# A change to a kernel

A Trainium2 kernel in raw Bass. Each change is traced through the code before it is run; then its result is given, and at the end why.

## The inputs

From the reference program:

~~~python
kernel_name = 'mk_seq_postln_d1_jaxref_r8_89a4b8'
~~~

The reference program's inputs, by name, type and shape:

~~~text
L0_attn_x: float32 [32, 256, 128]
L0_attn_Wq: float32 [16, 128, 64]
L0_attn_Wk: float32 [16, 128, 64]
L0_attn_Wv: float32 [16, 128, 64]
L0_attn_bq: float32 [16, 64]
L0_attn_bk: float32 [16, 64]
L0_attn_bv: float32 [16, 64]
L0_attn_Wo: float32 [1024, 128]
L0_attn_bo: float32 [128]
L0_ffn_gamma: float32 [128]
L0_ffn_beta: float32 [128]
L0_ffn_router_w: float32 [8, 128]
L0_ffn_W1: float32 [8, 128, 512]
L0_ffn_W2: float32 [8, 512, 128]
~~~

## The kernel

This version passes the check below. Parts that the changes do not touch are left out, as marked.

~~~python
from contextlib import ExitStack
import concourse.bass as bass
from concourse import mybir
F32 = mybir.dt.float32
F32R = mybir.dt.float32r
BF16 = mybir.dt.bfloat16
U32 = mybir.dt.uint32
I32 = mybir.dt.int32
ALU = mybir.AluOpType
ACT = mybir.ActivationFunctionType
AX = mybir.AxisListType
P = 128
# ... lines 13 to 16 left out
TOP = 2
BLOCKS = 2
ROWS = BLOCKS * P
WBUFS = 4
LATER = 71
SILU_FROM = 6
FBUFS = 6
EARLY = 11
FIRST_LOAD, LOAD_EVERY = 37, 3
ROUNDER = 8388608.0
YBUFS = 4
FIN = 4
NO_TOKEN = 1e6
def postln_block(nc, x, wq, wk, wv, bq, bk, bv, wo, bo, gamma, beta, router_wt, w1, w2, out):
    SEQS, S, D = x.shape
# ... lines 32 to 36 left out
    HID = w1.shape[1] // E
    CH = HID // P
    assert (S, D, DH, E, CH, TILES) == (256, P, 64, PAIRS, 4, 2)
# ... lines 40 to 42 left out
    TOKENS = SEQS * S
    CAP = TOKENS + ROWS
    TAIL = ROWS + 3 * S
    LINE = D + 5
    TOK, SLOT, GATE, MORE, KEEP = D, D + 1, D + 2, D + 3, D + 4
    NJ = (TOP * TOKENS + E * (ROWS - 1)) // ROWS
    COUNTED = 12
    NJ1 = -(-(TOP * COUNTED * S - E * (ROWS - 1)) // ROWS)
    STEPS_PER_EXPERT = -(-TOKENS // ROWS)
    FINS = TOKENS // P // FIN
# ... lines 53 to 55 left out
    SEQS_PER_FIN = FIN * P // S
    load_at = [FIRST_LOAD + LOAD_EVERY * f for f in range(EARLY)] + [66, 68, 70]
# ... lines 58 to 61 left out
    y_tok = nc.dram_tensor("y_tok", (TOP * TOKENS, D), F32, kind="Internal").ap()
    with ExitStack() as ctx:
# ... lines 64 to 67 left out
        def sem(name):
            return ctx.enter_context(nc.semaphore(name))
        f_y = sb("f_y", [P, FINS, TOP, FIN * D])
        early_use = f_y[:].rearrange("p f k d -> p (f k d)")
        f_buf = early_use[:, 0:FBUFS * TOP * FIN * D].rearrange("p (f k d) -> p f k d", f=FBUFS, k=TOP)
# ... lines 73 to 95 left out
        wo_sb = sb("wo_sb", [P, PAIRS, D])
        wo_hi = sb("wo_hi", [P, PAIRS, D], F32R)
        wo_lo = sb("wo_lo", [P, PAIRS, D], F32R)
# ... lines 99 to 107 left out
        bo_sb = sb("bo_sb", [P, D])
        gamma_sb = sb("gamma_sb", [P, 1])
        beta_sb = sb("beta_sb", [P, 1])
        ident = sb("ident", [P, P])
# ... lines 112 to 122 left out
        eps_sb = sb("eps_sb", [P, FIN])
        neg_half = sb("neg_half", [P, FIN])
        neg_one = sb("neg_one", [P, FIN])
        neg_two = sb("neg_two", [P, TILES])
        x_raw = sb("x_raw", [P, 2, TILES, D])
        xb = sb("xb", [P, TILES, D])
# ... lines 129 to 135 left out
        res = sb("res", [P, TILES, D])
# ... lines 137 to 155 left out
        r_idxf = sb("r_idxf", [P, TILES, TOP])
        chosen = sb("chosen", [P, TILES, TOP, E])
# ... lines 158 to 160 left out
        slot_part = sb("slot_part", [P, TILES, TOP, E])
        slot_four = sb("slot_four", [P, TILES * TOP, E // 2])
        slot_two = sb("slot_two", [P, TILES * TOP, E // 4])
        slot_f = sb("slot_f", [P, TILES, TOP])
        slot_now = sb("slot_now", [P, 2, TILES * TOP], I32)
        gates = sb("gates", [P, TILES, TOP])
# ... lines 167 to 211 left out
        f_stats = sb("f_stats", [P, FIN, 6])
        f_mv = sb("f_mv", [P, 2, FIN, 2])
        f_a = sb("f_a", [P, 2, FIN])
        f_r = sb("f_r", [P, 2, FIN])
        f_negmean = sb("f_negmean", [P, 2, FIN])
        f_shift = sb("f_shift", [P, 2, FIN])
        g_stats = sb("g_stats", [P, FIN, 6])
        g_mv = sb("g_mv", [P, 2, FIN, 2])
        g_a = sb("g_a", [P, 2, FIN])
        g_r = sb("g_r", [P, 2, FIN])
        ps_s = psum("ps_s", [P, 2, 2, 512])
        ps_a = psum("ps_a", [P, 2, 512])
        ps_b = psum("ps_b", [P, 512])
# ... lines 225 to 312 left out
        m_xlo_done = sem("m_xlo_done")
        m_tanh_done = sem("m_tanh_done")
        m_h_done = sem("m_h_done")
        m_silu_done = sem("m_silu_done")
        m_rows_done = sem("m_rows_done")
        m_second_done = sem("m_second_done")
        m_dest_done = sem("m_dest_done")
        m_extra_done = sem("m_extra_done")
        m_gate_done = sem("m_gate_done")
        m_scale_done = sem("m_scale_done")
        m_keep_done = sem("m_keep_done")
        m_y_sent = [sem("m_y_sent_%d" % i) for i in range(YBUFS)]
        f_y_loaded = [sem("f_y_loaded_%d" % i) for i in range(FINS)]
        f_sum_ready = sem("f_sum_ready")
        f_stats_done = sem("f_stats_done")
        f_mv_done = sem("f_mv_done")
        f_a_done = sem("f_a_done")
# ... lines 330 to 335 stand in the diff
        g_mv_done = sem("g_mv_done")
        g_a_done = sem("g_a_done")
        g_r_done = sem("g_r_done")
        g_out_done = sem("g_out_done")
        diag_done = sem("diag_done")
        table_ready = sem("table_ready")
        block = ctx.enter_context(nc.Block())
        def expert_out(j, i):
            return (ps_b if j % 2 == 0 else ps_a[:, 1])[:, i * P:(i + 1) * P]
        def logits_at(n):
            if n < SEQS:
                return ps_s[:, 1, 0, 384:384 + TILES * E]
            return ps_a[:, 1, 0:TILES * E] if n == SEQS else ps_f[:, 256:256 + TILES * E]
        def ranks_at(n):
            return ps_s[:, 1, 0, 384:384 + (TILES + 1) * E] if n < SEQS else ps_f[:, 384:384 + (TILES + 1) * E]
        def outputs_at(s):
            return ps_b if s % 2 == 0 or s == LAST - 1 else ps_f
        def second_v_at(count):
            return ps_b if count == SEQS * 4 else ps_f
        def projection_at():
            return ps_f[:, S:S + TILES * D].rearrange("p (i d) -> p i d", i=TILES)
        def hidden_at(j, half):
            return ps_s[:, j % 2, half, :].rearrange("p (c t) -> p c t", c=2)
        def wait_units(engine, j, half):
            if j < SILU_FROM:
                engine.wait_ge(m_h_done, j * 2 + half + 1)
            else:
                engine.wait_ge(m_silu_done, (j - SILU_FROM) * 2 + half + 1)
        def f_sum(f):
            return ps_s[:, f // 2 % 2, f % 2, :]
        def sequences(step):
            for n in range(SEQS):
                for q in range(QUADS):
                    step(n, q, n * QUADS + q)
        MID = range(1, SEQS)
        LATE = range(2, SEQS)
        @block.sync
        def _(sp):
            def load_x(n):
                sp.dma_start(x_raw[:, n], x[n].rearrange("(i p) d -> p i d", p=P)).then_inc(x_loaded[n], 16)
            load_x(0)
            for half in range(2):
                cols = slice(half * 512, (half + 1) * 512)
                for i, w in enumerate((wq, wk, wv)):
                    sp.dma_start(wqkv_raw[:, i, cols], w[:, cols]).then_inc(attn_w_loaded[half * 3 + i], 16)
            load_x(1)
            sp.dma_start(wo_sb[:], wo.rearrange("p (c d) -> p c d", c=PAIRS)).then_inc(wo_loaded, 16)
            sp.wait_ge(consts_ready, 1)
            sp.dma_start(queue[E * CAP:E * CAP + ROWS].rearrange("(i p) d -> p i d", p=P),
                         empty[:, 0:BLOCKS]).then_inc(spare_zeroed, 16)
            sp.dma_start(w1_raw, w1.rearrange("p (e c) -> p e c", e=E)).then_inc(w1_loaded, 16)
            sp.dma_start(m_w2[:], w2).then_inc(w2_loaded, 16)
            def step(n, q, d):
                if q == 1 and 1 <= n < SEQS - 1:
                    sp.wait_ge(xt_ready, n)
                    sp.wait_ge(xb_done, n)
                    sp.dma_start(x_raw[:, (n + 1) % 2], x[n + 1].rearrange("(i p) d -> p i d", p=P)
                                 ).then_inc(x_loaded[(n + 1) % 2], 16)
                if q == 3 and 2 <= n <= E + 1:
                    e = n - 2
                    sp.wait_ge(w1_hi_done, e + 1)
                    sp.dma_start(w1_rounded[:, e * HID:(e + 1) * HID], w1_part[:, e % 2]).then_inc(w1_stored[e % 2], 16)
                if q == 3 and n == SEQS - 2:
                    sp.wait_ge(tail_done, 1)
                    for e in range(E):
                        tail = sp.value_load(t_tail[0:1, e:e + 1], min_val=0, max_val=E * CAP - TAIL)
                        sp.dma_start(queue[bass.ds(tail, TAIL), :].rearrange("(p i) d -> p (i d)", p=P),
                                     empty[:].rearrange("p i d -> p (i d)")).then_inc(tails_zeroed, 16)
            sequences(step)
            def load_rows(j):
                buf = j % WBUFS
                if j >= WBUFS:
                    sp.wait_ge(m_xt_ready, j - WBUFS + 1)
                    sp.wait_ge(m_gate_done, j - WBUFS + 1)
                    sp.wait_ge(m_keep_done, j - WBUFS + 1)
                row = sp.value_load(tab_x[0:1, j:j + 1], min_val=0, max_val=E * CAP)
                sp.dma_start(m_x[:, buf], queue[bass.ds(row, ROWS), :].rearrange("(i p) d -> p i d", p=P)
                             ).then_inc(m_x_loaded[buf], 16)
            for par in range(2):
                sp.wait_ge(w1_stored[par], E // 2 * 16)
            sp.wait_ge(v_ready, SEQS * 4)
            for part in range(4):
                cols = slice(part * E * HID // 4, (part + 1) * E * HID // 4)
                sp.dma_start(weights[:, W1_HI:W1_LO].bitcast(F32)[:, cols], w1_rounded[:, cols]).then_inc(w1_hi_loaded, 16)
            sp.wait_ge(first_table_done, 1)
            for par in range(2):
                sp.wait_ge(tokens_sent[par], (COUNTED + 1 - par) // 2 * TILES * TOP * 16)
            load_rows(0)
            load_rows(1)
            y_parts = y_tok.rearrange("(k f p r) d -> k f p (r d)", k=TOP, p=P, f=FINS)
            out_parts = out.rearrange("s t d -> (s t) d").rearrange("(f p r) d -> f p (r d)", p=P, f=FINS)
            def load_outputs(f):
                for buf in range(YBUFS):
                    sp.wait_ge(m_y_sent[buf], ((steps_until(f) - 1 - buf) // YBUFS + 1) * BLOCKS * 16)
                if f >= FBUFS:
                    sp.wait_ge(f_out_stored[f % FBUFS], f // FBUFS * 16)
                for k in range(TOP):
                    sp.dma_start(f_buf[:, f % FBUFS, k, :], y_parts[k, f]).then_inc(f_y_loaded[f], 16)
            def store_outputs(f):
                if f < EARLY:
                    sp.wait_ge(g_out_done, f + 1)
                else:
                    sp.wait_ge(f_out_done, f + 1 - EARLY)
                sp.dma_start(out_parts[f], f_buf[:, f % FBUFS, 0, :]).then_inc(f_out_stored[f % FBUFS], 16)
            for j in range(NJ):
                if j + 2 == NJ1:
                    sp.wait_ge(table_done, 1)
                    sp.wait_ge(spare_zeroed, 16)
                    for par in range(2):
                        sp.wait_ge(tokens_sent[par], SEQS // 2 * TILES * TOP * 16)
                if j + 2 < NJ:
                    load_rows(j + 2)
                if j in load_at:
                    load_outputs(load_at.index(j))
                if j - 10 in load_at[:EARLY]:
                    store_outputs(load_at.index(j - 10))
# ... lines 452 to 463 stand in the diff
            pool.memset(mask[:], 0.0).then_inc(pool_const, 1)
            pool.memset(ones_bf[:], 1.0).then_inc(pool_const, 1)
            pool.memset(upto[:], 1.0).then_inc(pool_const, 1)
            pool.memset(empty[:], 0.0).then_inc(pool_const, 1)
            pool.iota(row_no[:], [[P, BLOCKS]], base=0, channel_multiplier=1,
                      allow_small_or_imprecise_dtypes=True)
            for par in range(2):
                pool.iota(z[:, par, :, TOK], [[P, TILES]], base=(par - 2) * S, channel_multiplier=1,
                          allow_small_or_imprecise_dtypes=True)
            pool.memset(eps_sb[:], EPS)
            pool.memset(neg_half[:], -0.5)
            pool.memset(neg_one[:], -1.0)
            pool.memset(neg_two[:], -2.0)
            pool.memset(t_limit[:], 0.0)
            pool.iota(expert_no[:], [[1, E]], base=0, channel_multiplier=0,
                      allow_small_or_imprecise_dtypes=True)
            pool.iota(expert_base[:], [[CAP, E]], base=0, channel_multiplier=0,
# ... lines 481 to 495 left out
            pool.affine_select(out=ident[:], in_=ident[:], compare_op=ALU.not_equal, fill=1.0, base=0,
# ... lines 497 to 506 left out
            def norm(n):
# ... lines 508 to 511 left out
                pool.tensor_scalar(ln_b[:], var, 1.0 + EPS, EPS * EPS, ALU.mult, ALU.add).then_inc(ln_link, 1)
                pool.tensor_tensor(ln_negmean[:], mean, neg_one[:, 0:TILES], ALU.mult).then_inc(ln_link, 1)
# ... lines 514 to 516 left out
                if n >= 3:
                    pool.wait_ge(tokens_sent[par], (n - 1 - par) * (TILES * TOP * 8))
                pool.tensor_tensor(z[:, par, :, TOK], z[:, par, :, TOK], two_seqs[:], ALU.add)
                pool.wait_ge(ln_link, link(4))
                pool.tensor_tensor(ln_shift_z[:], ln_negmean[:], ln_r12[:], ALU.mult).then_inc(ln_link, 1)
                pool.wait_ge(ln_link, link(5))
                for i in range(TILES):
                    ins = pool.tensor_scalar(z[:, par, i, 0:D], res[:, i, :], ln_r12[:, i:i + 1],
                                             ln_shift_z[:, i:i + 1], ALU.mult, ALU.add)
                ins.then_inc(z_done, 1)
                pool.tensor_tensor(ln_r1[:], ln_a[:], neg_half[:, 0:TILES], ALU.pow).then_inc(ln_link, 1)
                pool.tensor_tensor(ln_br[:], ln_b[:], ln_r12[:], ALU.mult).then_inc(ln_link, 1)
                pool.wait_ge(ln_link, link(6))
                pool.tensor_tensor(ln_r1neg[:], ln_r1[:], neg_two[:], ALU.mult).then_inc(ln_link, 1)
                pool.wait_ge(ln_link, link(8))
                pool.tensor_tensor(z[:, par, :, KEEP], ln_br[:], ln_r1neg[:], ALU.mult).then_inc(keep_done, 1)
            def slots(n):
                pool.wait_ge(ranks_done, n - 1)
                for i in range(TILES):
                    ins = pool.tensor_tensor(slot_part[:, i], chosen[:, i],
                                             slot_if[:, i].unsqueeze(1).to_broadcast([P, TOP, E]), ALU.mult)
                ins.then_inc(slot_part_done, 1)
                pool.wait_ge(slot_part_done, n - 1)
                half = slot_part[:].rearrange("p i k (a e) -> p (i k) a e", a=2)
                pool.tensor_tensor(slot_four[:], half[:, :, 0], half[:, :, 1], ALU.add).then_inc(slot_link, 1)
                pool.wait_ge(slot_link, (n - 2) * 2 + 1)
                half = slot_four[:].rearrange("p k (a e) -> p k a e", a=2)
                pool.tensor_tensor(slot_two[:], half[:, :, 0], half[:, :, 1], ALU.add).then_inc(slot_link, 1)
# ... lines 545 to 548 left out
                if n >= 4:
                    pool.wait_ge(tokens_sent[n % 2], (n - 2 - n % 2) * (TILES * TOP * 8))
# ... lines 551 to 555 left out
                pool.tensor_tensor(z[:, n % 2, :, MORE], gates[:, :, 1], gates[:, :, 0], ALU.subtract
                                   ).then_inc(slots_done, 1)
            def send_tokens(n, i):
# ... lines 559 to 564 left out
                for k in range(TOP):
                    col = i * TOP + k
# ... lines 567 to 569 left out
            def rest_of_w1(e):
                pool.wait_ge(w1_hi_done, e + 1)
                pool.tensor_tensor(weights[:, W1_LO + e * HID:W1_LO + (e + 1) * HID], w1_raw[:, e], w1_part[:, e % 2],
                                   ALU.subtract).then_inc(w1_lo_done, 1)
# ... lines 574 to 587 left out
            def rest_of_outputs(s):
                first = s % QUADS * 2
                pool.wait_ge(ot_hi_done, s + 1)
                pool.tensor_tensor(ot_lo[:, first:first + 2, :], ot[:, s % 2], ot_hi[:, first:first + 2, :].bitcast(F32),
                                   ALU.subtract).then_inc(ot_lo_done, 1)
            def split_projection():
# ... lines 594 to 596 left out
                pool.tensor_tensor(wo_lo[:], wo_sb[:], wo_hi[:].bitcast(F32), ALU.subtract).then_inc(wo_lo_done, 1)
# ... lines 598 to 634 left out
            def piece_power(f):
                par = f % 2
                pool.wait_ge(g_a_done, f + 1)
                if f >= 2:
                    pool.wait_ge(g_out_done, f - 1)
                pool.tensor_tensor(g_r[:, par], g_a[:, par], neg_half[:], ALU.pow).then_inc(g_r_done, 1)
            def rest_of_expert_weights(j):
                if j == NJ1:
                    pool.wait_ge(table_done, 1)
                pool.wait_ge(m_z_ready, (j - 1) * 2)
                col = pool.value_load(tab_w[0:1, j:j + 1], min_val=0, max_val=(E - 1) * HID)
                pool.tensor_copy(m_w1[:, j % 2, 1], weights[:, bass.ds(col + W1_LO, HID)].bitcast(F32)
                                 ).then_inc(m_w_lo_done, 1)
            for j in range(NJ):
                if LATER <= j + 2 < NJ:
                    rest_of_expert_weights(j + 2)
                if j == 9:
# ... lines 652 to 658 stand in the diff
                for i in range(BLOCKS):
                    pool.indirect_dma_start(
# ... lines 661 to 666 stand in the diff
                if f >= 2:
                    pool.wait_ge(f_out_done, f - 1)
                pool.tensor_tensor(f_r[:, par], f_a[:, par], neg_half[:], ALU.pow).then_inc(f_r_done, 1)
                pool.wait_ge(f_r_done, f + 1)
                pool.tensor_tensor(f_shift[:, par], f_negmean[:, par], f_r[:, par], ALU.mult).then_inc(f_shift_done, 1)
        @block.scalar
        def _(act):
            act.dma_start(bq_raw[:], bq).then_inc(bq_loaded, 16)
            act.dma_start(bk_sb[:], bk).then_inc(bk_loaded, 16)
            for dst, src in ((bv_sb, bv), (bo_sb, bo), (gamma_sb, gamma), (beta_sb, beta), (rw_sb, router_wt)):
                act.dma_start(dst[:], src).then_inc(small_loaded, 16)
            def evacuate_qk(d, pair):
                c = d % QUADS * 2 + pair
                act.wait_ge(qk_ready, d * 2 + pair + 1)
                act.activation(qk[:, pair, 0, :], ps_a[:, pair, 0:S], ACT.Identity, bias=bq_sb[:, c:c + 1])
                act.activation(qk[:, pair, 1, :], ps_a[:, pair, S:2 * S], ACT.Identity, bias=bk_sb[:, c:c + 1]
                               ).then_inc(qk_done, 1)
            def evacuate_second_v(count, half):
                act.wait_ge(v_ready, count)
                act.activation(v[:, 1, half * 512:(half + 1) * 512], second_v_at(count)[:], ACT.Copy).then_inc(v_second_done, 1)
# ... lines 687 to 697 left out
            def round_weights(half, i):
                cols = slice(half * 512, (half + 1) * 512)
                act.wait_ge(attn_w_loaded[half * 3 + i], 16)
                act.activation(wqkv_hi[:, i, cols], wqkv_raw[:, i, cols], ACT.Copy, scale=SCALE if i == 0 else 1.0
# ... lines 702 to 725 left out
            def round_input(n):
                act.wait_ge(xt_ready, n + 2)
                act.activation(xt_hi[:, (n + 1) % 2, :], ps_b[:, 0:S], ACT.Copy).then_inc(xt_hi_done, 1)
# ... lines 729 to 731 left out
            def step(n, q, d):
# ... lines 733 to 750 left out
                if d == LAST - 1:
                    first_pt(d)
                    act.wait_ge(zt_ready, n)
                    act.activation(xnt[:], ps_f[:, 0:S], ACT.Identity, scale=gamma_sb[:, 0:1],
# ... lines 755 to 766 left out
                if q == 3 and 1 <= n < SEQS - 1:
                    act.wait_ge(zt_ready, n)
                    act.activation(xnt[:], ps_b[:, 0:S], ACT.Identity, scale=gamma_sb[:, 0:1], bias=beta_sb[:, 0:1]
# ... lines 770 to 784 left out
            def affine(j):
# ... lines 786 to 789 left out
                act.activation(m_xf[:, j % 2, :], ps_a[:, 0, 0:ROWS], ACT.Identity, scale=gamma_sb[:, 0:1],
# ... lines 791 to 813 left out
            for j in range(NJ):
                if 1 <= j < NJ - 1:
                    affine(j + 1)
                for half in range(2):
                    act.wait_ge(m_z_ready, j * 2 + half + 1)
                    if j < SILU_FROM:
                        act.activation(m_tanh[j % 2][:, 2 * half:2 * half + 2, :], hidden_at(j, half), ACT.Tanh, scale=0.5
                                       ).then_inc(m_tanh_done, 1)
                    else:
                        act.activation(m_h[:, j % 2, 2 * half:2 * half + 2, :], hidden_at(j, half), ACT.Silu
                                       ).then_inc(m_silu_done, 1)
                if j == 0:
                    affine(1)
                if j + 2 < NJ:
                    expert_weights(j + 2)
                if j == 1:
                    copy_projection(SEQS)
                if j == 3:
                    act.wait_ge(zt_ready, SEQS)
                    act.activation(xnt[:], ps_f[:, 0:S], ACT.Identity, scale=gamma_sb[:, 0:1],
                                   bias=beta_sb[:, 0:1]).then_inc(xnt_done, 1)
                if j == 5:
# ... lines 836 to 846 stand in the diff
                cols = slice(half * 512, (half + 1) * 512)
                dve.wait_ge(attn_w_hi, half * 3 + i + 1)
                if i == 0:
                    ins = dve.scalar_tensor_tensor(out=wqkv_lo[:, 0, cols], in0=wqkv_raw[:, 0, cols], scalar=SCALE,
                                                   in1=wqkv_hi[:, 0, cols].bitcast(F32), op0=ALU.mult, op1=ALU.subtract)
                else:
                    ins = dve.tensor_tensor(wqkv_lo[:, i, cols], wqkv_raw[:, i, cols], wqkv_hi[:, i, cols].bitcast(F32),
                                            ALU.subtract)
                ins.then_inc(attn_w_lo, 1)
            def rest_of_xt(count, par):
                dve.wait_ge(xt_hi_done, count)
                dve.tensor_tensor(xt_lo[:, par, :], (ps_f if count == 1 else ps_b)[:, 0:S], xt_hi[:, par, :].bitcast(F32), ALU.subtract
                                  ).then_inc(xt_lo_done, 1)
            dve.wait_ge(bq_loaded, 16)
            dve.tensor_scalar(bq_sb[:], bq_raw[:], SCALE, None, ALU.mult).then_inc(biases_ready, 1)
            rest_of_xt(1, 0)
            rest_of_weights(0, 0)
# ... lines 864 to 873 left out
            def cumulate(steps):
                link(dve.tensor_tensor(t_cumpart[:], steps.unsqueeze(1).to_broadcast([P, E, E]), upto[:], ALU.mult))
                link(dve.tensor_reduce(t_cum[:], t_cumpart[:], AX.X, ALU.add))
            def past_experts(first, last):
                n = last - first
                link(dve.tensor_tensor(t_past[:, 0:n], t_cum[:].unsqueeze(1).to_broadcast([P, n, E]),
                                       step_no[:, 0:n].unsqueeze(2).to_broadcast([P, n, E]), ALU.is_le))
            def count_experts(first, last):
                link(dve.tensor_reduce(t_expert[:, first:last], t_past[:, 0:last - first], AX.X, ALU.add))
            def find_offsets(first, last):
                n = last - first
                link(dve.tensor_tensor(t_part[:, 0:n], t_past[:, 0:n], t_jump[:].unsqueeze(1).to_broadcast([P, n, E]),
                                       ALU.mult))
                link(dve.tensor_reduce(t_offset[:, first:last], t_part[:, 0:n], AX.X, ALU.add))
            def first_table(part):
# ... lines 889 to 893 left out
                if part == 2:
                    cumulate(t_steps[:])
                    link(dve.tensor_scalar(t_jump[:], t_steps[:], -float(ROWS), float(CAP), ALU.mult, ALU.add))
# ... lines 897 to 900 left out
                if part == 5:
                    find_offsets(0, NJ1)
                    link(dve.scalar_tensor_tensor(out=t_row[:, 0:NJ1], in0=step_no[:, 0:NJ1], scalar=float(ROWS),
                                                  in1=t_offset[:, 0:NJ1], op0=ALU.mult, op1=ALU.add))
                if part == 6:
                    dve.tensor_scalar(tab_w[:, 0:NJ1], t_expert[0:1, 0:NJ1], float(E - 1), float(HID), ALU.min, ALU.mult)
                    dve.tensor_scalar(tab_x[:, 0:NJ1], t_row[0:1, 0:NJ1], float(E * CAP), None, ALU.min
                                      ).then_inc(first_table_done, 1)
            def second_table(part):
# ... lines 910 to 913 left out
                if part == 0:
                    dve.memset(t_ends[:, 0:1], 0.0)
                    link(dve.tensor_scalar(t_limit[:, 1:E + 1], t_cum[:], float(NJ1), None, ALU.min))
                    link(dve.tensor_tensor(t_stage[:, 0, :], t_limit[:, 1:E + 1], t_limit[:, 0:E], ALU.subtract))
                    dve.wait_ge(ranks_done, SEQS)
                    link(dve.tensor_tensor(t_blocks, next_slot[:, COUNTED:SEQS + 1:2, :], by_stage(expert_base[:]),
                                           ALU.subtract))
                    link(dve.tensor_scalar(t_blocks, t_blocks, (ROWS - 1) / 2.0, 1.0 / ROWS, ALU.add, ALU.mult))
                    link(dve.tensor_scalar(t_blocks, t_blocks, ROUNDER, None, ALU.add))
                    link(dve.scalar_tensor_tensor(out=t_stage[:, 1:STAGES + 1, :], in0=t_blocks, scalar=ROUNDER,
                                                  in1=by_stage(t_stage[:, 0, :]), op0=ALU.subtract, op1=ALU.max))
                if part == 1:
                    link(dve.tensor_tensor(t_prepart, t_stage.unsqueeze(2).to_broadcast([P, STAGES + 1, E, E]),
                                           upto[:].unsqueeze(1).to_broadcast([P, STAGES + 1, E, E]), ALU.mult))
                    link(dve.tensor_reduce(t_prefix, t_prepart, AX.X, ALU.add))
                if part == 2:
                    link(dve.tensor_tensor(t_rest, t_prefix[:, 0:STAGES, E - 1:E].to_broadcast([P, STAGES, E]),
                                           t_prefix[:, 0:STAGES, :], ALU.subtract))
                    link(dve.scalar_tensor_tensor(out=ends, in0=t_prefix[:, 1:STAGES + 1, :], scalar=-float(NJ1),
                                                  in1=t_rest, op0=ALU.add, op1=ALU.add))
                    link(dve.tensor_tensor(t_from, t_stage[:, 0:STAGES, :], starts, ALU.subtract))
                    link(dve.scalar_tensor_tensor(out=t_from, in0=t_from, scalar=float(ROWS), in1=by_stage(base_low[:]),
                                                  op0=ALU.mult, op1=ALU.add))
                    link(dve.tensor_scalar(t_in, starts, row_no[:, 0:1], None, ALU.is_le))
                    link(dve.scalar_tensor_tensor(out=t_in, in0=ends, scalar=row_no[:, 0:1], in1=t_in,
                                                  op0=ALU.is_gt, op1=ALU.mult))
                if part == 3:
                    link(dve.scalar_tensor_tensor(out=t_value, in0=t_from, scalar=pos_rows[:, 0:1], in1=t_in,
                                                  op0=ALU.add, op1=ALU.mult))
                    link(dve.tensor_reduce(t_pair[:, 0:1], t_value.rearrange("p a b -> p (a b)"), AX.X, ALU.add))
                    link(dve.tensor_tensor(t_value, t_in, by_stage(expert_col[:]), ALU.mult))
                    link(dve.tensor_reduce(t_pair[:, 1:2], t_value.rearrange("p a b -> p (a b)"), AX.X, ALU.add))
                    link(dve.tensor_scalar(t_pair[:, 0:1], t_pair[:, 0:1], float(E * CAP), None, ALU.add))
                    dve.tensor_scalar(t_diag[:, 0, :], ident[:, 0:NJ2], t_pair[:, 0:1], None, ALU.mult)
                    dve.tensor_scalar(t_diag[:, 1, :], ident[:, 0:NJ2], t_pair[:, 1:2], None, ALU.mult
# ... lines 949 to 968 left out
            def scale(d, pair, h):
# ... lines 970 to 972 left out
                dve.tensor_scalar(row[:, 0:2 * P], row[:, 0:2 * P], inv_sums[:, d % 2, pair, h, 0:1], None, ALU.mult)
                ins = dve.tensor_scalar(row[:, 2 * P:3 * P], row[:, 2 * P:3 * P],
                                        inv_sums[:, d % 2, pair, h, 1:2], None, ALU.mult)
# ... lines 976 to 981 left out
            def evacuate_first_v(count, half):
                dve.wait_ge(v_ready, count)
                dve.tensor_copy(v[:, 0, half * 512:(half + 1) * 512], ps_b[:]).then_inc(v_first_done, 1)
# ... lines 985 to 996 left out
            def find_gates(n):
                dve.wait_ge(r_idx_done, n - 1)
                dve.tensor_copy(r_idxf[:], r_idx[:, :, 0:TOP]).then_inc(r_idxf_done, 1)
                if n >= 3:
                    dve.wait_ge(slots_done, n - 2)
                dve.tensor_tensor(gates[:], r_top[:, :, 0:TOP], r_inv[:].unsqueeze(2).to_broadcast([P, TILES, TOP]),
                                  ALU.mult).then_inc(gates_done, 1)
            def find_chosen(n):
                dve.wait_ge(r_idxf_done, n - 1)
                for i in range(TILES):
                    ins = dve.tensor_tensor(chosen[:, i], r_idxf[:, i].unsqueeze(2).to_broadcast([P, TOP, E]),
                                            expert_no[:].unsqueeze(1).to_broadcast([P, TOP, E]),
# ... lines 1009 to 1020 left out
            def statistics(n):
                dve.wait_ge(res_done, n)
                for i in range(TILES):
                    ins = dve.bn_stats(stats[:, i, :], res[:, i, :])
# ... lines 1025 to 1032 left out
            def keep_counts(n, q):
                if q == 3:
# ... lines 1035 to 1037 left out
                    if n == SEQS - 3:
                        link(dve.scalar_tensor_tensor(out=t_count[:], in0=next_slot[:, COUNTED, :], scalar=-float(ROWS),
                                                      in1=expert_base[:], op0=ALU.add, op1=ALU.subtract))
# ... lines 1041 to 1065 left out
            def step(n, q, d):
# ... lines 1067 to 1104 left out
                if n == 0 and q == 1:
                    dve.wait_ge(bo_ready, 1)
                    dve.tensor_tensor(bo_sb[:], ps_f[:, 0:D], bo_sb[:], ALU.add).then_inc(bo_done, 1)
# ... lines 1108 to 1131 left out
            def destinations(j):
                dve.wait_ge(m_x_loaded[j % WBUFS], (j // WBUFS + 1) * 16)
                line = m_x[:, j % WBUFS]
                dve.scalar_tensor_tensor(out=m_second[:, j % 2, :], in0=line[:, :, SLOT], scalar=t_row[:, j:j + 1],
                                         in1=row_no[:], op0=ALU.subtract, op1=ALU.is_equal
# ... lines 1137 to 1140 left out
                dve.scalar_tensor_tensor(out=m_dest[:, j % (2 * YBUFS), :], in0=m_second[:, j % 2, :], scalar=float(TOKENS),
                                         in1=line[:, :, TOK], op0=ALU.mult, op1=ALU.add).then_inc(m_dest_done, 1)
                dve.scalar_tensor_tensor(out=m_scale[:, j % 2, :], in0=m_second[:, j % 2, :], scalar=1.0,
                                         in1=line[:, :, KEEP], op0=ALU.subtract, op1=ALU.mult
                                         ).then_inc(m_scale_done, 1)
                if j < SILU_FROM:
                    dve.scalar_tensor_tensor(out=m_extra[:, j % 2, :], in0=m_second[:, j % 2, :], scalar=0.5,
                                             in1=line[:, :, MORE], op0=ALU.mult, op1=ALU.mult).then_inc(m_extra_done, 1)
                else:
                    dve.tensor_tensor(m_extra[:, j % 2, :], m_second[:, j % 2, :], line[:, :, MORE], ALU.mult
                                      ).then_inc(m_extra_done, 1)
                dve.wait_ge(m_scale_done, j + 1)
                for i in range(BLOCKS):
                    ins = dve.tensor_scalar(m_keep[:, j % 3, i, :], line[:, i, 0:D], m_scale[:, j % 2, i:i + 1], None,
                                            ALU.mult)
                ins.then_inc(m_keep_done, 1)
                dve.wait_ge(m_extra_done, j + 1)
                dve.scalar_tensor_tensor(out=m_gate[:, j % 4, :], in0=line[:, :, GATE],
                                         scalar=0.5 if j < SILU_FROM else 1.0, in1=m_extra[:, j % 2, :],
                                         op0=ALU.mult, op1=ALU.add).then_inc(m_gate_done, 1)
            def rest_of_x(j):
# ... lines 1162 to 1164 left out
                dve.tensor_tensor(m_xlo[:, j % 2, :], m_xf[:, j % 2, :], m_xhi[:, j % 2, :].bitcast(F32), ALU.subtract
                                  ).then_inc(m_xlo_done, 1)
            def rows(j):
# ... lines 1168 to 1172 left out
                for i in range(BLOCKS):
                    ins = dve.scalar_tensor_tensor(out=m_y[:, j % YBUFS, i, :], in0=expert_out(j, i),
                                                   scalar=m_gate[:, j % 4, i:i + 1], in1=m_keep[:, j % 3, i, :],
                                                   op0=ALU.mult, op1=ALU.add)
                ins.then_inc(m_rows_done, 1)
            def piece_sum(f):
                both = f_buf[:, f % FBUFS]
                dve.wait_ge(f_y_loaded[f], TOP * 16)
                dve.tensor_tensor(both[:, 0, :], both[:, 0, :], both[:, 1, :], ALU.add).then_inc(g_sum_done, 1)
            def piece_statistics(f):
                dve.wait_ge(g_sum_done, f + 1)
                for i in range(FIN):
                    ins = dve.bn_stats(g_stats[:, i, :], f_buf[:, f % FBUFS, 0, i * D:(i + 1) * D])
                ins.then_inc(g_stats_done, 1)
            def piece_variance(f):
                par = f % 2
                dve.wait_ge(g_stats_done, f + 1)
                for i in range(FIN):
# ... lines 1191 to 1194 left out
            def piece_scale(f, half):
                par = f % 2
                dve.wait_ge(g_r_done, f + 1)
                for i in range(half * FIN // 2, (half + 1) * FIN // 2):
                    cols = f_buf[:, f % FBUFS, 0, i * D:(i + 1) * D]
                    ins = dve.tensor_scalar(cols, cols, g_mv[:, par, i, 0:1], g_r[:, par, i:i + 1],
                                            ALU.subtract, ALU.mult)
                if half == 1:
                    ins.then_inc(g_out_done, 1)
# ... lines 1204 to 1206 left out
            for j in range(NJ):
# ... lines 1208 to 1212 left out
                for half in range(2) if j < SILU_FROM else ():
                    dve.wait_ge(m_tanh_done, j * 2 + half + 1)
                    if j >= 2 and half == 0:
                        dve.wait_ge(m_rows_ready, j - 1)
                    dve.scalar_tensor_tensor(out=m_h[:, j % 2, 2 * half:2 * half + 2, :],
                                             in0=m_tanh[j % 2][:, 2 * half:2 * half + 2, :], scalar=1.0,
                                             in1=hidden_at(j, half), op0=ALU.add, op1=ALU.mult
# ... lines 1220 to 1235 left out
                    router(SEQS + 1)
                if j == 7:
                    places(SEQS + 1)
                if 8 <= j < 12:
                    second_table(j - 8)
                if j == 13:
                    second_table(4)
                if j - 1 in load_at[:EARLY]:
                    piece_sum(load_at.index(j - 1))
                if j - 2 in load_at[:EARLY]:
                    piece_statistics(load_at.index(j - 2))
                if j - 3 in load_at[:EARLY]:
                    piece_variance(load_at.index(j - 3))
                if j - 6 in load_at[:EARLY]:
                    piece_scale(load_at.index(j - 6), 0)
                if j - 7 in load_at[:EARLY]:
# ... lines 1252 to 1265 stand in the diff
                if f >= 2:
                    dve.wait_ge(f_shift_done, f - 1)
                for i in range(FIN):
                    ins = dve.bn_aggr(f_mv[:, par, i, :], f_stats[:, i, :])
                ins.then_inc(f_mv_done, 1)
# ... lines 1271 to 1276 stand in the diff
                for i, (lhs, rhs) in enumerate(terms):
                    ins = pe.matmul(dst, lhs, rhs, start=(i == 0), stop=(i == len(terms) - 1))
                return ins
            def split_terms(hi, lo, rhs_hi, rhs_lo):
                return [(hi, rhs_hi), (hi, rhs_lo), (lo, rhs_hi)]
            def qk_projection(par, c, pair):
                cols = slice(c * P, (c + 1) * P)
                for i in range(2):
                    ins = product(ps_a[:, pair, i * S:(i + 1) * S],
                                  split_terms(wqkv_hi[:, i, cols], wqkv_lo[:, i, cols],
                                              xt_hi[:, par, :], xt_lo[:, par, :]))
                ins.then_inc(qk_ready, 1)
            def v_projection(par, half, tile, dst):
                toks, cols = slice(tile * P, (tile + 1) * P), slice(half * 512, (half + 1) * 512)
                product(dst[:], split_terms(xt_hi[:, par, toks], xt_lo[:, par, toks], wqkv_hi[:, 2, cols],
                                             wqkv_lo[:, 2, cols])).then_inc(v_ready, 1)
            def scores(pair):
                for h in range(2):
                    r = slice(h * DH, (h + 1) * DH)
                    pe.matmul(ps_s[:, pair, h, 0:2 * P], qk[r, pair, 0, P:2 * P], qk[r, pair, 1, :], start=True, stop=True)
                for h in range(2):
                    r = slice(h * DH, (h + 1) * DH)
# ... lines 1299 to 1301 left out
            def attention_output(s, pair):
                c, dst_bank = s % QUADS * 2 + pair, outputs_at(s)
                for k, dst, src in ((0, slice(0, 2 * P), slice(0, 2 * P)), (1, slice(P, 2 * P), slice(2 * P, 3 * P))):
                    for h in range(2):
                        r = slice(h * DH, (h + 1) * DH)
                        cols = slice(pair * S + dst.start, pair * S + dst.stop)
                        ins = pe.matmul(dst_bank[r, cols], v[:, k, c * P + h * DH:c * P + (h + 1) * DH],
                                        pt[:, s % 2, pair, h, src],
                                        start=(k == 0), stop=(k == 1), skip_group_check=True)
                return ins
            def transpose_probs(buf, pair):
                for h in range(2):
                    for dst, src in ((0, 2 * P), (P, 0), (2 * P, P)):
                        ins = pe.transpose(ps_s[:, pair, h, dst:dst + P], probs[:, buf, pair, h, src:src + P], ident[:])
# ... lines 1316 to 1349 left out
            def transpose_projection(n):
                pe.wait_ge(out_t_done, n)
                for i in range(TILES):
                    ins = pe.transpose(projection_at()[:, i, :], out_t[:, i * P:(i + 1) * P], ident[:])
                ins.then_inc(proj_ready, 1)
            def transpose_input(n):
                for i in range(TILES):
                    ins = pe.transpose((ps_f if n == 0 else ps_b)[:, i * P:(i + 1) * P], x_raw[:, n % 2, i, :], ident[:])
                ins.then_inc(xt_ready, 1)
            def transpose_x(j):
# ... lines 1360 to 1362 left out
                for i in range(BLOCKS):
                    ins = pe.transpose(ps_a[:, 0, i * P:(i + 1) * P], m_x[:, j % WBUFS, i, 0:D], ident[:])
                ins.then_inc(m_xt_ready, 1)
            def first_half_of_v(n):
# ... lines 1367 to 1371 left out
                v_projection(n % 2, 0, 0, ps_b)
# ... lines 1373 to 1376 left out
            def second_half_of_v(n):
# ... lines 1378 to 1382 left out
                v_projection(n % 2, 1, 0, ps_b)
# ... lines 1384 to 1398 left out
            def step(n, q, d):
# ... lines 1400 to 1430 left out
                if q == 1:
# ... lines 1432 to 1437 left out
                    else:
# ... lines 1439 to 1441 left out
                        product(ps_f[:, 0:D], [(bv_wide[:, c, :], wo_sb[:, c, :]) for c in range(PAIRS)]
# ... lines 1443 to 1450 left out
                if q == 2:
                    if n == SEQS - 1:
                        pe.wait_ge(ot_done, n * QUADS - 1)
                        v_projection(n % 2, 1, 0, ps_b)
# ... lines 1455 to 1471 left out
                    if n == SEQS - 1:
                        pe.wait_ge(v_first_done, n * 2 + 2)
                        v_projection(n % 2, 1, 1, ps_b)
                if q == 3:
# ... lines 1476 to 1491 left out
                    if 1 <= n < SEQS - 1:
                        pe.wait_ge(z_done, n)
                        pe.wait_ge(ot_done, d - 2)
                        for i in range(TILES):
                            ins = pe.transpose(ps_b[:, i * P:(i + 1) * P], z[:, (n - 1) % 2, i, 0:D], ident[:])
                        ins.then_inc(zt_ready, 1)
                    if n == SEQS - 1:
                        pe.wait_ge(z_done, n)
                        pe.wait_ge(ot_done, LAST - 2)
                        for i in range(TILES):
                            ins = pe.transpose(ps_f[:, i * P:(i + 1) * P], z[:, (n - 1) % 2, i, 0:D], ident[:])
# ... lines 1503 to 1506 left out
            def keep_clock(dst, count):
                for i in range(count):
                    pe.matmul(dst, ident[:], ident[:], start=True, stop=True)
            transpose_input(0)
            keep_clock(ps_b[:, 0:P], 6)
# ... lines 1512 to 1562 left out
            for j in range(NJ):
# ... lines 1564 to 1572 left out
                if j == 3:
                    pe.wait_ge(z_done, SEQS)
                    pe.wait_ge(ranks_done, SEQS - 1)
                    for i in range(TILES):
                        ins = pe.transpose(ps_f[:, i * P:(i + 1) * P], z[:, (SEQS - 1) % 2, i, 0:D], ident[:])
# ... lines 1578 to 1587 left out
                    pe.wait_ge(chosen_any_done, SEQS)
                    ranks(SEQS + 1)
                if j >= 1:
                    output(j - 1, col)
                    col = second_layer(j)
                if j == 1:
                    transpose_projection(SEQS)
                if j == 2:
                    pe.wait_ge(r_diff_done, SEQS - 1)
                    pe.wait_ge(chosen_any_done, SEQS - 1)
                    pe.wait_ge(res_done, SEQS)
                    ranks(SEQS)
            output(NJ - 1, col)
            for f in range(FINS - EARLY):
                if f == FINS - EARLY - 1:
                    keep_clock(ps_f[:, 0:P], 20)
                pe.wait_ge(f_y_loaded[f + EARLY], TOP * 16)
# ... lines 1605 to 1614 stand in the diff
    import concourse.bacc as bacc
    from concourse.bass_utils import run_bass_kernel_spmd
    def columns(a, n):
        a = np.asarray(a)
        return a.reshape(n, P, -1).transpose(1, 0, 2).reshape(P, -1)
    def by_input(w):
        w = np.asarray(w)
        return w.transpose(1, 0, 2).reshape(P, -1)
    ins = {
        "x": L0_attn_x,
        "wq": by_input(L0_attn_Wq), "wk": by_input(L0_attn_Wk), "wv": by_input(L0_attn_Wv),
        "bq": columns(L0_attn_bq, PAIRS), "bk": columns(L0_attn_bk, PAIRS), "bv": columns(L0_attn_bv, PAIRS),
        "wo": columns(L0_attn_Wo, PAIRS),
        "bo": np.broadcast_to(np.asarray(L0_attn_bo), (P, P)),
        "gamma": np.asarray(L0_ffn_gamma).reshape(P, 1), "beta": np.asarray(L0_ffn_beta).reshape(P, 1),
        "router_wt": np.asarray(L0_ffn_router_w).T,
        "w1": by_input(L0_ffn_W1),
# ... lines 1632 to 1644 left out
~~~

## The check

Each version is built for the chip and then run in the instruction-level simulator with its race detector on. The run must end, and the outputs must be finite and agree with the reference within bounds. A version can fail by a data race, a semaphore race, a deadlock, NaN or inf, wrong values, a read of memory that it has not written, or a refusal by the build. The simulator fills memory that was never written with NaN and refuses most reads of bytes that still belong to an earlier tile.

## Change 1, to the kernel above

~~~diff
--- before.py
+++ after.py
@@ -330,6 +330,8 @@
         f_r_done = sem("f_r_done")
         f_shift_done = sem("f_shift_done")
         f_out_done = sem("f_out_done")
+        f_last_sum_ready = sem("f_last_sum_ready")
+        f_last_out_done = [sem("f_last_out_done_act"), sem("f_last_out_done_dve")]
         f_out_stored = [sem("f_out_stored_%d" % i) for i in range(FBUFS)]
         g_sum_done = sem("g_sum_done")
         g_stats_done = sem("g_stats_done")
@@ -452,12 +454,17 @@
             store_outputs(8)
             load_outputs(14)
             store_outputs(9)
-            store_outputs(10)
             load_outputs(15)
-            for f in range(EARLY, FINS):
+            for f in range(10, FINS - 1):
                 store_outputs(f)
+            last = FINS - 1
+            for half in range(2):
+                sp.wait_ge(f_last_out_done[half], 1)
+                cols = slice(half * FIN * D // 2, (half + 1) * FIN * D // 2)
+                sp.dma_start(out_parts[last][:, cols], f_buf[:, last % FBUFS, 0, cols]).then_inc(f_out_stored[last % FBUFS], 16)
             for buf in range(FBUFS):
-                sp.wait_ge(f_out_stored[buf], ((FINS - 1 - buf) // FBUFS + 1) * 16)
+                stores = (FINS - 1 - buf) // FBUFS + 1 + (1 if buf == last % FBUFS else 0)
+                sp.wait_ge(f_out_stored[buf], stores * 16)
         @block.gpsimd
         def _(pool):
             pool.memset(ident[:], 0.0).then_inc(pool_const, 1)
@@ -652,7 +659,7 @@
                     slots(SEQS + 1)
                     for i in range(TILES):
                         send_tokens(SEQS + 1, i)
-                if j - 2 in load_at[:EARLY]:
+                if j - 2 in load_at[:EARLY - 1]:
                     piece_power(load_at.index(j - 2))
                 pool.wait_ge(m_dest_done, j + 1)
                 pool.wait_ge(m_rows_done, j + 1)
@@ -661,6 +668,7 @@
                         y_tok, bass.IndirectOffsetOnAxis(ap=m_dest[:, j % (2 * YBUFS), i:i + 1], axis=0),
                         m_y[:, j % YBUFS, i, :], None, bounds_check=TOP * TOKENS - 1, oob_is_err=False
                     ).then_inc(m_y_sent[j % YBUFS], 16)
+            piece_power(EARLY - 1)
             for f in range(FINS - EARLY):
                 par = f % 2
                 pool.wait_ge(f_a_done, f + 1)
@@ -836,11 +844,11 @@
                     router_exponentials(SEQS + 1)
             for f in range(FINS - EARLY):
                 act.wait_ge(f_shift_done, f + 1)
-                for i in range(FIN):
+                for i in range(FIN if f < FINS - EARLY - 1 else FIN // 2):
                     cols = slice(i * D, (i + 1) * D)
                     ins = act.activation(f_buf[:, (f + EARLY) % FBUFS, 0, cols], f_sum(f)[:, cols], ACT.Identity,
                                          scale=f_r[:, f % 2, i:i + 1], bias=f_shift[:, f % 2, i:i + 1])
-                ins.then_inc(f_out_done, 1)
+                ins.then_inc(f_out_done if f < FINS - EARLY - 1 else f_last_out_done[0], 1)
         @block.vector
         def _(dve):
             def rest_of_weights(half, i):
@@ -1252,14 +1260,15 @@
                     piece_scale(load_at.index(j - 7), 1)
             rows(NJ - 1)
             piece_scale(EARLY - 2, 1)
-            piece_scale(EARLY - 1, 0)
-            piece_scale(EARLY - 1, 1)
             for f in range(FINS - EARLY):
                 par = f % 2
-                dve.wait_ge(f_sum_ready, f + 1)
+                if f < FINS - EARLY - 1:
+                    dve.wait_ge(f_sum_ready, f + 1)
                 if f >= 1:
                     dve.wait_ge(f_mv_done, f)
                 for i in range(FIN):
+                    if f == FINS - EARLY - 1:
+                        dve.wait_ge(f_last_sum_ready, i + 1)
                     ins = dve.bn_stats(f_stats[:, i, :], f_sum(f)[:, i * D:(i + 1) * D])
                 ins.then_inc(f_stats_done, 1)
                 dve.wait_ge(f_stats_done, f + 1)
@@ -1271,6 +1280,16 @@
                 dve.wait_ge(f_mv_done, f + 1)
                 dve.tensor_scalar(f_negmean[:, par], f_mv[:, par, :, 0], -1.0, None, ALU.mult)
                 dve.tensor_scalar(f_a[:, par], f_mv[:, par, :, 1], EPS, None, ALU.add).then_inc(f_a_done, 1)
+                if f == 0:
+                    piece_scale(EARLY - 1, 0)
+                    piece_scale(EARLY - 1, 1)
+            last = FINS - EARLY - 1
+            dve.wait_ge(f_r_done, last + 1)
+            for i in range(FIN // 2, FIN):
+                cols = slice(i * D, (i + 1) * D)
+                ins = dve.tensor_scalar(f_buf[:, (FINS - 1) % FBUFS, 0, cols], f_sum(last)[:, cols],
+                                        f_mv[:, last % 2, i, 0:1], f_r[:, last % 2, i:i + 1], ALU.subtract, ALU.mult)
+            ins.then_inc(f_last_out_done[1], 1)
         @block.tensor
         def _(pe):
             def product(dst, terms):
@@ -1605,10 +1624,18 @@
                 if f >= 4:
                     pe.wait_ge(f_out_done, f - 3)
                     pe.wait_ge(f_mv_done, f - 3)
-                for k in range(TOP):
-                    ins = pe.matmul(f_sum(f), ident[:], f_buf[:, (f + EARLY) % FBUFS, k, :], start=(k == 0),
-                                    stop=(k == TOP - 1))
-                ins.then_inc(f_sum_ready, 1)
+                if f < FINS - EARLY - 1:
+                    for k in range(TOP):
+                        ins = pe.matmul(f_sum(f), ident[:], f_buf[:, (f + EARLY) % FBUFS, k, :], start=(k == 0),
+                                        stop=(k == TOP - 1))
+                    ins.then_inc(f_sum_ready, 1)
+                else:
+                    for i in range(FIN):
+                        cols = slice(i * D, (i + 1) * D)
+                        for k in range(TOP):
+                            ins = pe.matmul(f_sum(f)[:, cols], ident[:], f_buf[:, (f + EARLY) % FBUFS, k, cols],
+                                            start=(k == 0), stop=(k == TOP - 1))
+                        ins.then_inc(f_last_sum_ready, 1)
 def kernel(L0_attn_x, L0_attn_Wq, L0_attn_Wk, L0_attn_Wv, L0_attn_bq, L0_attn_bk, L0_attn_bv, L0_attn_Wo,
            L0_attn_bo, L0_ffn_gamma, L0_ffn_beta, L0_ffn_router_w, L0_ffn_W1, L0_ffn_W2):
     import numpy as np
~~~

### Trace

1. The hunks in order.
- Semaphores: `f_last_sum_ready` and the pair `f_last_out_done` are added.
- SP: `store_outputs(10)` moves behind `load_outputs(15)`. The last piece is stored as two column halves, and the closing count for its buffer rises by one store.
- Pool: `piece_power(EARLY - 1)` moves from the j loop to behind it.
- ACT: the last piece gets `FIN // 2` activations and signals `f_last_out_done[0]`.
- DVE: `piece_scale(EARLY - 1, ...)` moves behind the f = 0 statistics. The last piece's `bn_stats` wait per column block. A new `tensor_scalar` loop writes blocks 2 and 3.
- PE: the last piece becomes four two-matmul groups in `f_sum(f)`, one increment each.

2. The constants. `load_at` has 11 + 3 entries, and `load_outputs(14)` and `load_outputs(15)` follow, so FINS = 16. The late pieces are f = 0..4, standing for pieces 11..15. `f_sum(f)` is `ps_s[:, f // 2 % 2, f % 2, :]`, so f = 0 is bank (0,0), f = 1 is (0,1), f = 2 is (1,0), f = 3 is (1,1), and f = 4 is (0,0) again. Each is one 512-column fp32 bank.

3. Do the SP stores and loads still order? `load_outputs(15)` waits `f_out_stored[3]` >= 2 * 16, met by stores 3 and 9. `load_outputs(14)` waits `f_out_stored[2]` >= 32, met by stores 2 and 8. Neither needs store 10, which uses buffer 4. Store 10 waits `g_out_done` >= 11. Stores 11..14 wait `f_out_done` 1..4, and ACT posts exactly four, for f = 0..3.

4. The closing wait: buffer 3 has stores 3, 9 and two halves of 15, and the formula gives (15 - 3)//6 + 1 + 1 = 4, so 64. Two DMAs share the semaphore there, and the Trainium skill's DMA page warns about intermediate counts, but only the full sum 64 is waited for, so no partial count is used. Other buffers keep their old totals.

5. Could the moved `piece_power(10)` block a ring of waits? It waits `g_a_done` >= 11, fed by `piece_variance(10)`. With `load_at[10]` = 67 that runs at j = 70. NJ is (16384 + 8 * 255)//256 = 71, so j = 70 is the last trip. It also waits `g_out_done` >= 9, from piece 8, whose second half is at j = 61 + 7 = 68. DVE then posts `f_a_done` for f = 0 without needing the moved `piece_power(10)`, and only afterwards waits `g_r_done` >= 11. Pool has issued that power before its own f = 0 wait. No cycle forms.

6. Counts around the last piece. Pool at f = 4 waits `f_out_done` >= 3, which is reached. PE at f = 4 waits `f_out_done` >= 1 and `f_mv_done` >= 1, so bank (0,0) is free of f = 0's readers. `f_sum_ready` reaches 4 and DVE waits for at most 4. The DVE waits on `f_last_sum_ready` run 1, 2, 3, 4, each met by one matmul group in order.

7. Do the four starts in one bank damage each other? `start=(k == 0)` clears the written bits over the bank, not the data. Group i has finished both matmuls before group i + 1 starts, so its sums remain. Values are intact: block 0 is y0 + y1, and likewise for the others.

8. Who touches bank (0,0) while the groups run? PE at f = 4:
   `pe.matmul(f_sum(f)[:, cols], ident[:], ..., start=(k == 0), stop=(k == TOP - 1))`, then `ins.then_inc(f_last_sum_ready, 1)`. It goes straight on to i = 1, with no wait inside the loop.
   DVE: `dve.wait_ge(f_last_sum_ready, i + 1)` and then `bn_stats` on `f_sum(f)[:, i * D:(i + 1) * D]`.
   At value 1 DVE reads columns 0:128 of bank (0,0), partitions 0..127. PE meanwhile writes columns 128:256 of that bank on the same partitions. At 2 it reads 128:256 while PE writes 256:384, and at 3 it reads 256:384 while PE writes 384:512.

9. Does any line hold PE back? PE waits only `f_y_loaded[15]`, `f_out_done` and `f_mv_done`, all before the loop. DVE posts nothing per block that PE waits for. The bytes differ, but the Trainium skill's PSUM page says a TensorE write and a VectorE read of one bank and quadrant collide even on disjoint columns, and asks for guarding by bank × quadrant. In the older form one `f_sum_ready` after both whole-bank matmuls kept reader and writer apart, and pieces f and f + 1 sat in different banks.

10. A second place: the final halves. ACT waits `f_shift_done` >= 5 and reads columns 0:256 of `f_sum(4)`. DVE waits `f_r_done` >= 5 and reads `f_sum(last)[:, cols]` for columns 256:512. Nothing orders the two, and both are in bank (0,0). By the same page, ScalarE-read against VectorE-read is also a collision. Neither access writes.

11. The remaining new accesses. The DVE `tensor_scalar` has one PSUM tensor input, an SBUF output and [P, 1] fp32 scalars in SBUF, a legal form. `f_mv[:, 0]` was waited on through `f_mv_done`, and `f_r[:, 0]` through `f_r_done`. Writes to buffer 3 follow all four PE groups, because the statistics needed `f_last_sum_ready` = 4. ACT writes columns 0:256 and DVE 256:512, disjoint, and each store half waits on its own semaphore. (x - mean) * r equals the ACT form x * r - mean * r.

12. Weighing. Values, counts and stores hold. The unordered PE write and DVE read in bank (0,0) occurs on the last piece, on every schedule where PE goes on at once, and it comes before the ACT/DVE read pair. The forecast is a reported PSUM bank conflict between the last piece's matmuls and `bn_stats`. The remaining doubt is whether the detector looks at banks or only at bytes.

Verdict before the run: it fails with a data race (chance of passing: 24 in 100).

### Result

The version failed with a data race.

~~~text
PsumBankConflict: PSUM bank conflict (core 0): DVE READ(ps_s) and the earlier PE WRITE(ps_s) both use PSUM bank 0, partitions 0-31, and nothing orders them: the earlier instruction is PE instruction #8301 and engine DVE is only synchronized with PE instructions through #8295.
Prior Instruction I-31090 :  PE Matmult out=[dt.float32@ps_s_set+384:[[2048, 128], [1, 128]]] in=[dt.float32@f_y_set+3968:[[16384, 128], [1, 128]], dt.float32@ident_set:[[128, 128], [1, 128]]] start_tensor_calc=False stop_tensor_calc=True tile_size=(128, 128) tile_position=(0, 0)  update:S[f_last_sum_ready]++1
Current Instruction I-17746 : DVE BNStats wait:S[f_last_sum_ready]>=1 out=[dt.float32@f_stats_set:[[24, 128], [1, 6]]] in=[dt.float32@ps_s_set:[[2048, 128], [1, 128]]] 
~~~

## Trying a fix

Step 8 found this: the PE write is the column 384:512 matmul of the last piece, the DVE read is `bn_stats` on block 0 after `f_last_sum_ready` >= 1, both in bank 0. Separate banks per block keep the overlap and also separate step 10's ACT and DVE reads.

~~~diff
--- before.py
+++ after.py
@@ -366,4 +366,8 @@
         def f_sum(f):
             return ps_s[:, f // 2 % 2, f % 2, :]
+        def f_block(f, i):
+            if f < FINS - EARLY - 1:
+                return f_sum(f)[:, i * D:(i + 1) * D]
+            return (ps_a[:, 0], ps_a[:, 1], ps_b, ps_f)[i][:, 0:D]
         def sequences(step):
             for n in range(SEQS):
@@ -847,5 +851,5 @@
                 for i in range(FIN if f < FINS - EARLY - 1 else FIN // 2):
                     cols = slice(i * D, (i + 1) * D)
-                    ins = act.activation(f_buf[:, (f + EARLY) % FBUFS, 0, cols], f_sum(f)[:, cols], ACT.Identity,
+                    ins = act.activation(f_buf[:, (f + EARLY) % FBUFS, 0, cols], f_block(f, i), ACT.Identity,
                                          scale=f_r[:, f % 2, i:i + 1], bias=f_shift[:, f % 2, i:i + 1])
                 ins.then_inc(f_out_done if f < FINS - EARLY - 1 else f_last_out_done[0], 1)
@@ -1270,5 +1274,5 @@
                     if f == FINS - EARLY - 1:
                         dve.wait_ge(f_last_sum_ready, i + 1)
-                    ins = dve.bn_stats(f_stats[:, i, :], f_sum(f)[:, i * D:(i + 1) * D])
+                    ins = dve.bn_stats(f_stats[:, i, :], f_block(f, i))
                 ins.then_inc(f_stats_done, 1)
                 dve.wait_ge(f_stats_done, f + 1)
@@ -1288,5 +1292,5 @@
             for i in range(FIN // 2, FIN):
                 cols = slice(i * D, (i + 1) * D)
-                ins = dve.tensor_scalar(f_buf[:, (FINS - 1) % FBUFS, 0, cols], f_sum(last)[:, cols],
+                ins = dve.tensor_scalar(f_buf[:, (FINS - 1) % FBUFS, 0, cols], f_block(last, i),
                                         f_mv[:, last % 2, i, 0:1], f_r[:, last % 2, i:i + 1], ALU.subtract, ALU.mult)
             ins.then_inc(f_last_out_done[1], 1)
@@ -1634,5 +1638,5 @@
                         cols = slice(i * D, (i + 1) * D)
                         for k in range(TOP):
-                            ins = pe.matmul(f_sum(f)[:, cols], ident[:], f_buf[:, (f + EARLY) % FBUFS, k, cols],
+                            ins = pe.matmul(f_block(f, i), ident[:], f_buf[:, (f + EARLY) % FBUFS, k, cols],
                                             start=(k == 0), stop=(k == TOP - 1))
                         ins.then_inc(f_last_sum_ready, 1)
~~~

Each block of the last piece now has its own bank, so later matmuls miss the bank DVE reads, and ACT and DVE finish in different banks. The new risk is an old reader of `ps_a`, `ps_b` or `ps_f`. PE waits `f_out_done` >= 1 and `f_mv_done` >= 1, which follow all expert-phase reads in ACT's and DVE's program order. No count changes. The small remaining doubt is a left-out line or a fault hidden behind the first. Chance of passing: 90 in 100.

The patched version passed the check.

The pass confirms that one bank per block cures the reported pair; the patched version was not run on a chip. PE still runs its four groups without a wait, so the patch gives up no overlap and undoes no part of the change. It takes up four banks where the last piece used one. The same patch separates the final ACT and DVE reads, but no run tested that part alone. The printed code shows no other place to mend.

## Why change 1 failed

The rule is in the PSUM page of the Trainium skill: two engines in one bank × quadrant must be ordered, whichever columns they touch. Before the change, one `f_sum_ready` after both whole-bank matmuls protected the same statistics read.

A chip would be exposed too: the page measures a TensorE write against a VectorE read as `PSUM_COLLISION`, disjoint columns included. This kernel on a chip: not run.

The trace in hindsight. Steps 8 and 9 decided it. The message names the last group against the first statistics read, a wider pair than the neighbouring ones that step 8 lists, with the same cause. Recounted: 16 pieces, 71 trips, variance of piece 10 at j = 70 and closing count 64 all hold. The doubt whether the detector looks at banks or bytes is settled: banks. Step 10's unordered ACT and DVE reads of one bank were not reported here. The patched version lacks them, since ACT reads the two banks of `ps_a` while DVE reads `ps_b` and `ps_f`. Whether the checker would object to that read pair was not run.

To carry over. When a PSUM result is split so that a reader starts on the first part while PE still writes the rest, check that the reader and the matmuls still to come touch different banks or different 32-partition quadrants, or that a wait orders the two engines. Disjoint columns of one bank do not separate two engines.
